# A change to a kernel

A Trainium2 kernel in raw Bass. Each change is traced through the code before it is run; then its result is given, and at the end why.

## The inputs

The reference program's inputs, by name, type and shape:

~~~text
x: float32 [1250, 1024]
src: int32 [20000]
dst: int32 [20000]
L0_gnn_W: float32 [1024, 1024]
L0_gnn_b: float32 [1024]
L0_mix_Wq: float32 [1024, 1024]
L0_mix_bq: float32 [1024]
L0_mix_Wk: float32 [1024, 1024]
L0_mix_bk: float32 [1024]
L0_mix_Wv: float32 [1024, 1024]
L0_mix_bv: float32 [1024]
L0_mix_Wo: float32 [1024, 1024]
L0_mix_bo: float32 [1024]
L0_mix_P: float32 [16, 64, 64]
L0_ffn_Wg: float32 [8, 1024, 128]
L0_ffn_Wu: float32 [8, 1024, 128]
L0_ffn_Wd: float32 [8, 128, 1024]
L0_ffn_Wr: float32 [1024, 8]
L0_ffn_temperature: float32 [1]
~~~

## The kernel

This version passes the check below. Parts that the changes do not touch are left out, as marked.

~~~python
from contextlib import ExitStack
import concourse.bass as bass
import numpy as np
from concourse import mybir
F32 = mybir.dt.float32
F32R = mybir.dt.float32r
F16 = mybir.dt.float16
I32 = mybir.dt.int32
ALU = mybir.AluOpType
ACT = mybir.ActivationFunctionType
AX_X = mybir.AxisListType.X
RMAX = bass.bass_isa.ReduceOp.max
P = 128
N = 1250
D = 1024
NT = (N + P - 1) // P
NP = NT * P
KC = D // P
W = D // 2
BANK = 512
HD = 64
E_EDGES = 20000
NCH = (E_EDGES + 4 * P - 1) // (4 * P) * 4
NEXP = 8
# ... lines 25 to 31 left out
NWIN = NP // WIN
# ... lines 33 to 39 left out
HALF = NT // 2
# ... lines 41 to 60 left out
    for hf in range(2):
# ... lines 62 to 72 left out
    for hf in range(2):
# ... lines 74 to 84 left out
OS = OH + 40960
# ... lines 86 to 89 left out
def gps_layer(nc, x, src, dst, wk_nat, wq_nat, pbd, bk_col, bq_col, wv_pan, bv, wh_pan, bh, wo_t, bo,
              wgu_pan, wd_pan, wr_t, temp, out):
    ctx = ExitStack()
    with ctx:
        def at(name, shape, dt, off):
            return nc.alloc_sbuf_tensor_at(name, shape, dt, offset=off)
        def sem(name):
            return ctx.enter_context(nc.semaphore(name))
# ... lines 98 to 109 left out
        mr_d = dram("mr_d", [2, P, KC, W])
        mt_d = dram("mt_d", [4, 2, P, 4, W])
        c_d = dram("c_d", [NT, P, NP])
# ... lines 113 to 117 left out
        (ident, wr, wrs, zlog, wexp, dis, vscale, tmp_t, flag, degi, lnw, stats0, bqf) = lay_out((
            ("ident", [P, P], F32), ("wr", [P, KC * NEXP], F32), ("wrs", [P, KC, 2 * NEXP], F32R),
            ("zlog", [P, NT * NEXP], F32), ("wexp", [P, NT * NEXP], F32), ("dis", [P, NT], F32),
            ("vscale", [P, NT], F32), ("tmp_t", [P, 2], F32), ("flag", [P, 1], I32), ("degi", [P, 2], F32),
            ("lnw", [P, 2, 20], F32), ("stats0", [P, NT, 12], F32), ("bqf", [P, KC], F32)), OC, TOP)
# ... lines 123 to 164 left out
        mixR = [at(f"mix{k}R", [P, W], F32, OS + 8192 + 2048 * k) for k in range(4)]
        mixL = [at(f"mix{k}L", [P, W], F32R, OS + 8192 + 2048 * k) for k in range(4)]
        mixH = at("mixH", [P, W], F32R, OS)
        own = at("own", [P, 4, P], F32, OS + 2048)
# ... lines 169 to 175 left out
        cR = [at(f"cR{k}", [P, NT, P], F32, off) for k, off in enumerate(coff)]
        cL = [at(f"cL{k}", [P, NT, P], F32R, off) for k, off in enumerate(coff)]
        cH = [at(f"cH{k}", [P, NT, P], F32R, off + 5120) for k, off in enumerate(coff)]
        xz = [[at(f"xz{h}{k}", [P, W], F32, OS + 8192 * h + 2048 * k) for k in range(2)] for h in range(2)]
# ... lines 180 to 186 left out
        guR = at("guR", [P, 2, 2, KC, P], F32, OW1)
        guL = at("guL", [P, 2, 2, KC, P], F32R, OW1)
        guH = at("guH", [P, 2, 2, KC, P], F32R, OW1 + 16384)
# ... lines 190 to 194 left out
        wdH = [at(f"wd{q}H", [P, 4, W], F32R, off) for q, off in enumerate(
            (OW0, OW0 + 16384, OH, OH + 16384, OX + 20480, OW1, OW1 + 16384))]
        wdL = [at(f"wd{q}L", [P, 4, W], F32R, off) for q, off in enumerate(
            (OW0 + 8192, OW0 + 24576, OH + 8192, OH + 24576, OX + 28672, OW1 + 8192, OW1 + 24576))]
        hx_off = ((OS, OS + 8192, OS + 4096), (OS + 2048, OS + 6144, OX + 36864))
        hxH = [[at(f"hx{s}{k}H", [P, 4, P], F32R, off) for k, off in enumerate(hx_off[s])] for s in range(2)]
        hxL = [[at(f"hx{s}{k}L", [P, 4, P], F32R, off + 2048) for k, off in enumerate(hx_off[s])] for s in range(2)]
# ... lines 202 to 212 left out
        def by4(rows):
            return rows.rearrange("q (k n) -> q k n", k=4)
# ... lines 215 to 230 left out
        def ob(d):
            first, last, room = next(load for load in O_LOADS if load[0] <= d < load[1])
            room += d - first
            return ob_few[:, room, :] if room < 4 else ob_many[:, room - 4, :] if room < 12 else ob_fifth[:]
        def ob_in(d):
            n = next(n for n, load in enumerate(O_LOADS) if load[0] <= d < load[1])
            return in_o[O_LANDING[n]], 16 * O_LANDING[:n + 1].count(O_LANDING[n]) + (16, 16, 16, 16, 112, 96)[O_LANDING[n]]
        def x1_rows(hf, t):
            if hf == 0 and t < HALF:
                return by4(rows4[:, t, :] if t < 4 else row5[:])
            return tokens(0, hf, t)
        def room(s, d):
            if s:
                return by4(ob(d))
            return x1_rows(*down_out(d))
        def room_in(s, d):
            if s:
                return ob_in(d)
# ... lines 249 to 255 stand in the diff
        def bank(b, n=BANK):
            return ps[:, b * BANK:b * BANK + n]
        def job_bank(name):
            return bank(2 + JOB[name] % 3)
        def t1_bank(t, h):
            return bank(6 + h if t == 1 else h)
        PAIR = ((0, 1), (5, 6), (2, 3), (4, 7))
        D_BANK = (0, 1, 5, 6, 2, 3, 4, 7)
        def down_bank(group, r):
            return bank(D_BANK[(group * HALF + r) % 8])
# ... lines 266 to 277 left out
        m_st = [sem(f"m_st{k}") for k in range(2)]
        in_bh = sem("in_bh")
        deg_way = sem("deg_way")
# ... lines 281 to 287 stand in the diff
        in_wb = [sem(f"in_wb{k}") for k in range(2)]
        in_gu = [[sem(f"in_gu{k}_{g}") for g in range(2)] for k in range(2)]
        in_d = [sem(f"in_d{k}") for k in range(2)]
        wd_st = [sem(f"wd_st_{part}") for part in ("hi", "lo")]
# ... lines 292 to 334 left out
        c_own = sem("c_own")
# ... lines 336 to 342 left out
        t2_done = sem("t2_done")
        x2h = sem("x2h")
        x2l = sem("x2l")
# ... lines 346 to 352 left out
        gu_hi = sem("gu_hi")
        gu_lo = sem("gu_lo")
# ... lines 355 to 358 left out
        wd_mix = sem("wd_mix")
        wd_hi = sem("wd_hi")
        wd_lo = sem("wd_lo")
# ... lines 362 to 393 left out
        def _(sp):
# ... lines 395 to 448 left out
            for t in range(NT):
                for w in WINDOWS.get(NT + t, ()):
# ... lines 451 to 473 left out
            def store_m(g, h):
# ... lines 475 to 479 left out
                sp.dma_start(mr_d[h, :, g, :], mR[:, k % 2, :]).then_inc(m_st[k % 2], 16)
# ... lines 481 to 513 left out
            sp.wait_ge(*made(("q", 23)))
            load_panel(1, wh_pan[1])
            for p in range(2):
# ... lines 517 to 533 stand in the diff
                    source = mt_d[q - 2, part] if 2 <= q < 6 else m_d[q // 6, part, :, blocks, :]
                    sp.dma_start((mwH, mwL)[part][q % 2][:].bitcast(F32), source).then_inc(in_w[0][2 * (q % 2) + part], 16)
            def load_q(t):
                sp.wait_ge(*made(("h", 1, t)))
                cols = slice(t * P, (t + 1) * P)
# ... lines 539 to 571 stand in the diff
                sp.dma_start(room(0, d), by4(source)).then_inc(room_in(0, d)[0], 16)
            def load_c(i):
                t, before = i % NT, C_BEFORE[i]
# ... lines 575 to 577 left out
                sp.dma_start(cR[C_ROOM[i]][:], c_d[:, :, t * P:(t + 1) * P].rearrange("c q r -> q c r"))\
# ... lines 579 to 581 left out
            sp.wait_ge(wd_st[0], 256)
            sp.wait_ge(wd_st[1], 256)
            sp.dma_start(rows4[:], x[0:4, :, 0:W].rearrange("t q n -> q t n")).then_inc(in_o[4], 16)
            load_row(4)
            for q in range(2, 7):
                sp.wait_ge(d_mm, HALF * (q - 1))
                load_mix_panel(q)
# ... lines 589 to 592 left out
            sp.wait_ge(own_st, 160)
# ... lines 594 to 603 left out
            def store_sums(i):
                hf, t = i // NT, i % NT
                sp.wait_ge(a_dr, i + 1)
                sp.dma_start(by4(x1_d[t][:, hf * W:(hf + 1) * W]), x1_rows(hf, t)).then_inc(x1_st[t % 4], 16)
            def load_gu(e):
# ... lines 609 to 611 left out
                for g in range(2):
                    source = wgu_pan[e // 4, g].rearrange("q (k n) -> q k n", n=W)[:, :, e % 4 * P:(e % 4 + 1) * P]
                    sp.dma_start(guR[:, p, g], source).then_inc(in_gu[p][g], 16)
# ... lines 615 to 639 left out
            def load_down(k, rows_half, cols_half, landing):
                source = wd_pan[cols_half].rearrange("q (k n) -> q k n", n=W)[:, 4 * rows_half:4 * rows_half + 4, :]
                sp.dma_start(wdq[k][:], source).then_inc(in_d[landing // 5], 16)
            def store_down(k, part):
                sp.wait_ge((wd_hi, wd_lo)[part], 16 + k + 1)
                sp.dma_start(wd_d[MADE[k] - 2, part], (wdH, wdL)[part][1][:].bitcast(F32)).then_inc(wd_st[part], 16)
# ... lines 646 to 648 left out
            def make_panels(n):
# ... lines 650 to 657 left out
                if n == 8:
                    store_down(1, 1)
                    sp.wait_ge(wd_st[0], 256 + 32)
# ... lines 661 to 669 left out
                if n == 14:
# ... lines 671 to 673 left out
                    sp.wait_ge(wd_st[1], 256 + 80)
# ... lines 675 to 692 left out
            sp.wait_ge(wd_st[0], 256 + 80)
# ... lines 694 to 719 left out
        def _(pool):
            pool.memset(ident[:], 0.0).then_inc(ident_ok, 1)
            pool.wait_ge(ident_ok, 1)
            pool.affine_select(out=ident[:], in_=ident[:], compare_op=ALU.not_equal, fill=1.0, base=0,
# ... lines 724 to 758 left out
            for w in range(NWIN):
# ... lines 760 to 762 left out
                pool.tensor_tensor(acc[:], acc[:], cw[:, w % 3, :], ALU.add).then_inc(acc_step, 1)
# ... lines 764 to 774 left out
            for j in range(24):
# ... lines 776 to 780 left out
                    pool.wait_ge(dg_max, 1)
                    pool.partition_all_reduce(degi[:, 1:2], degi[:, 0:1], P, RMAX).then_inc(dg_max, 1)
                if j in (15, 17, 19, 21):
# ... lines 784 to 796 stand in the diff
                for n in range(4 * k, 4 * k + 4):
                    room_of = MIX_MADE[n % 4][0]
                    pool.wait_ge(wd_mix, 4 * k + 4)
# ... lines 800 to 805 stand in the diff
                pool.wait_ge(u_ok, 2 * HALF * s + (0, HALF, 0)[g] + r + 1)
                earlier = u3(s, r) if g == 1 else u2[s][:, r]
                pool.tensor_tensor(room(s, d), room(s, d), earlier, ALU.add).then_inc(o_sum, 1)
            for d in range(HALF, 2 * NT):
                add_earlier(0, d)
            def add_bias(d):
                pool.wait_ge(d_dr, d + 1)
                pool.tensor_tensor(room(0, d), room(0, d), by4(bob[:, W:D]), ALU.add).then_inc(x_in[1], 1)
# ... lines 814 to 825 left out
            def gu_low(e):
                p = e % 2
                for g in range(2):
                    pool.wait_ge(gu_hi, 2 * e + g + 1)
                    pool.tensor_tensor(guL[:, p, g], guR[:, p, g], guH[:, p, g].bitcast(F32), ALU.subtract)\
                        .then_inc(gu_lo, 1)
            def mixed_panel(k):
                first, second, target, op = ((0, 1, 1, ALU.subtract), (1, 2, 1, ALU.add), (0, 1, 0, ALU.subtract),
                                             (0, 1, 1, ALU.subtract))[k]
                if k != 2:
                    pool.wait_ge(in_d[0], 256 + 16 * (2, 3, 3, 4)[k])
                pool.tensor_tensor(wdq[target][:], wdq[first][:], wdq[second][:], op).then_inc(wd_mix, 1)
            def panel_low(k):
                source, high, low = ((0, 1, 1), (1, 1, 1), (1, 1, 1), (0, 1, 1), (1, 1, 1), (1, 0, 0), (3, 1, 1))[k]
                pool.wait_ge(wd_hi, 16 + k + 1)
                if 1 <= k < 5:
                    pool.wait_ge(wd_st[1], 256 + 16 * k)
                if k:
                    pool.wait_ge(wd_mix, 16 + (0, 1, 2, 3, 4, 4, 4)[k])
                pool.tensor_tensor(wdL[low][:], wdq[source][:], wdH[high][:].bitcast(F32), ALU.subtract).then_inc(wd_lo, 1)
# ... lines 846 to 870 left out
        def _(act):
# ... lines 872 to 885 left out
            def x_hi(t, h):
                act.wait_ge(t1_done, 2 * t + h + 1)
                act.activation(xnH[:, 4 * h:4 * h + 4, t * P:(t + 1) * P],
                               t1_bank(t, h).rearrange("q (k n) -> q k n", k=4), ACT.Copy).then_inc(xh_done, 1)
            def panel_hi(k, piece, use):
                kcs = slice(2 * piece, 2 * piece + 2)
                act.wait_ge(in_w[k][piece], 16 * use)
                act.activation(wH[k][:, kcs, :], wR[k][:, kcs, :], ACT.Copy).then_inc(pan_hi, 1)
            def fold_high(f, kc):
                name = ("fold", f, kc)
                act.wait_ge(*made(name))
                act.activation(wH[(1, 1, 0, 1)[f]][:, kc, :], job_bank(name), ACT.Copy).then_inc(fold_hi, 1)
# ... lines 898 to 912 left out
            for t in range(NT):
# ... lines 914 to 920 left out
                if t == 1:
                    act.wait_ge(bias_mm, 1)
                    folded = bank(5, 2 * KC).rearrange("q (c k) -> q k c", k=2)
                    act.activation(bkf[:], folded[:, 0, :], ACT.Copy).then_inc(bias_ev, 1)
                    act.activation(bqf[:], folded[:, 1, :], ACT.Copy, scale=1.0 / HD ** 0.5).then_inc(bias_ev, 1)
                if t == 2:
                    act.wait_ge(bias_mm, 2)
                    act.activation(fbr[:], bank(5)[0:KC, P:2 * P], ACT.Copy).then_inc(bias_ev, 1)
                if 1 <= t <= KC:
                    fold_high(0, t - 1)
            def window_out(w):
# ... lines 932 to 935 left out
                act.activation(cw[:, w % 3, :], bank(6 + w % 2, SRCG), ACT.Copy).then_inc(win_out, 1)
# ... lines 937 to 940 left out
            for s in range(NT, 4 * NT):
# ... lines 942 to 946 left out
                for w in WINDOWS.get(s, ()):
# ... lines 948 to 962 left out
            def wo_high(g):
# ... lines 964 to 966 left out
                act.activation(woH[g % 2][:], woR[g % 2][:], ACT.Copy).then_inc(wo_hi, 1)
            def m_high(g, h):
# ... lines 969 to 972 left out
                act.activation(mH[:, k % 2, :], job_bank(name), ACT.Copy).then_inc(m_hi, 1)
            for j in range(24):
                if j == 0:
# ... lines 976 to 980 left out
                    act.activation(kvH[:, 0:4, :], kvF0[:], ACT.Copy).then_inc(kv_hi, 1)
                    act.wait_ge(kvf, 4)
                    act.activation(kvH[:, 4:8, :], kvF1[:], ACT.Copy).then_inc(kv_hi, 1)
# ... lines 984 to 998 left out
            def h_high(hf, t):
# ... lines 1000 to 1002 left out
                act.activation(target, source, ACT.Copy, scale=dis[:, t:t + 1]).then_inc(h_hi, 1)
            for c in range(3):
                act.wait_ge(q_st[c], 16 * KC)
# ... lines 1006 to 1012 stand in the diff
                act.activation(mixH[:], mixR[MIX_MADE[n % 4][0]][:], ACT.Copy).then_inc(wd_hi, 1)
            def token_high(s, i):
                q, r = divmod(i, HALF)
                if q in (0, 1, 4) and s == 0:
                    act.wait_ge(in_q[q // 4], 32 * HALF)
# ... lines 1018 to 1024 left out
                if s == 0 and i == 0:
                    act.wait_ge(own_st, 160)
                    act.wait_ge(wd_st[0], 256)
                    act.wait_ge(wd_lo, 16)
                if s == 0 and i == 1:
                    act.wait_ge(wd_st[1], 256)
# ... lines 1031 to 1034 left out
                if i >= 3:
                    act.wait_ge(d_mm, 7 * HALF * s + i - 2)
                act.activation(hxH[s][i % 3][:], hx_source(s, i), ACT.Copy).then_inc(hx_hi, 1)
# ... lines 1038 to 1053 stand in the diff
                    first_product_out(0, i - 3)
            def count_high(i):
                k = C_ROOM[i]
                act.wait_ge(in_c[i % 4], 16 * (i // 4 + 1))
                act.activation(cH[k][:], cR[k][:], ACT.Copy).then_inc(c_hi, 1)
            def x2_hi(t, h):
                act.wait_ge(t2_done, 2 * t + h + 1)
# ... lines 1061 to 1067 stand in the diff
            def ln2_out(t):
                act.wait_ge(x1s, NT + X2_STEPS * (t + 1))
                if t >= 2:
                    act.wait_ge(t2_done, 2 * (t - 1))
# ... lines 1072 to 1099 stand in the diff
                if k == 0:
                    act.wait_ge(c_lo, 2 * NT)
                act.wait_ge(a_done, 2 * NT)
                act.activation(zTs[:, first * P:last * P], bank((4, 7, 4)[k])[0:2 * NEXP, 0:(last - first) * P],
                               ACT.Copy).then_inc(z_out, 1)
            z_evac(0)
            z_evac(1)
# ... lines 1107 to 1113 stand in the diff
                act.wait_ge(gate_mm, n + 1)
                if n >= 2:
                    act.wait_ge(prod_step, 2 * (n - 2) + 2)
                act.activation(sil[:, n % 2, 0:cols], bank(PAIR[n % 4][0], cols), ACT.Silu).then_inc(silu_done, 1)
            def panel_high(k):
                source, target = ((0, 1), (1, 1), (1, 1), (0, 1), (1, 1), (1, 0), (3, 1))[k]
                if k == 0:
                    act.wait_ge(in_d[0], 256 + 32)
                elif k == 5:
                    act.wait_ge(in_d[0], 256 + 80)
                elif k == 6:
                    act.wait_ge(in_d[1], 16)
                else:
                    act.wait_ge(wd_mix, 16 + k)
                if k in (1, 3, 4):
                    act.wait_ge(wd_st[0], 256 + 16 * k)
                if k == 6:
                    act.wait_ge(wd_st[0], 256 + 80)
                if k:
                    act.wait_ge(wd_lo, 16 + (k if k < 6 else 5))
                act.activation(wdH[target][:], wdq[source][:], ACT.Copy).then_inc(wd_hi, 1)
# ... lines 1135 to 1140 left out
            act.activation(wT[:], bank(4)[0:NT * NEXP, 0:P], ACT.Copy).then_inc(wT_out, 1)
            gate(0)
            for n in range(24):
                e, c = n // 3, n % 3
# ... lines 1145 to 1151 stand in the diff
                    token_high(1, n - 20)
            for i in range(2, 7 * HALF):
                token_high(1, i)
# ... lines 1155 to 1157 left out
        def _(dve):
# ... lines 1159 to 1163 left out
            def refine(value, y, t, out_y, step, s):
# ... lines 1165 to 1168 left out
                dve.tensor_scalar(t, t, -0.5, 1.5, ALU.mult, ALU.add).then_inc(step, 1)
# ... lines 1170 to 1172 left out
            def refine_row(value, y, t, out_y, step, s):
                dve.tensor_scalar(t, y, y, value, ALU.mult, ALU.mult).then_inc(step, 1)
                dve.wait_ge(step, s + 1)
                dve.tensor_scalar(t, t, -0.5, 1.5, ALU.mult, ALU.add).then_inc(step, 1)
# ... lines 1177 to 1179 left out
            def ln1_stats(t):
# ... lines 1181 to 1187 left out
                dve.tensor_scalar(st[:, 14:15], st[:, 13:14], EPS, None, ALU.add).then_inc(ln_step, 1)
# ... lines 1189 to 1204 left out
            def v_out(hf, t):
# ... lines 1206 to 1211 left out
                dve.tensor_tensor(vst[:, t, :], job_bank(name), bvb[:], ALU.add).then_inc(ev, 1)
            def k_out(hf, t):
# ... lines 1214 to 1219 left out
                dve.tensor_tensor(ktmp[:, t % 2, :], job_bank(name), kbb[:], ALU.add).then_inc(ev, 1)
# ... lines 1221 to 1330 left out
            def kv_out(hf):
# ... lines 1332 to 1335 left out
                for k in range(2):
                    own = slice(k * HD, (k + 1) * HD)
                    dve.tensor_copy(target[own, :, own], bank(5, 4 * HD).rearrange("q (g m) -> q g m", g=4)[own, :, :])\
                       .then_inc(kvf, 1)
            for s in range(NT, 4 * NT):
# ... lines 1341 to 1344 left out
                for portion in PORTIONS.get(s, ()):
# ... lines 1346 to 1368 left out
            for j in range(24):
# ... lines 1370 to 1373 left out
                if j == 0:
                    for hf in range(2):
                        own = slice(4 * hf, 4 * hf + 4)
                        dve.wait_ge(kv_hi, hf + 1)
                        dve.tensor_tensor(kvL[:, own, :], (kvF0, kvF1)[hf][:], kvH[:, own, :].bitcast(F32), ALU.subtract)\
                           .then_inc(kv_lo, 1)
                if j == 1:
                    dve.wait_ge(deg_mm, 1)
                    dve.tensor_scalar(drow[:], bank(6)[0:4, 0:SRCG], 1.0, None, ALU.add).then_inc(dg, 1)
# ... lines 1383 to 1392 left out
            def h_out(hf, t):
# ... lines 1394 to 1397 left out
                dve.tensor_tensor(htmp[:, t % 2, :], job_bank(name), bhb[:, hf * W:(hf + 1) * W], ALU.add)\
                   .then_inc(ev, 1)
            def h_low(hf, t):
                dve.wait_ge(h_hi, hf * NT + t + 1)
                if hf == 0:
                    low, high, source = hL0[:, t, :], hH0[:, t, :], htmp[:, t % 2, :]
                else:
                    cols = slice(t * P, (t + 1) * P)
                    low, high = xnL[:, 0:4, cols], xnH[:, 0:4, cols]
                    source = htmp[:, t % 2, :].rearrange("q (k n) -> q k n", k=4)
                dve.scalar_tensor_tensor(out=low, in0=source, scalar=dis[:, t:t + 1], in1=high.bitcast(F32),
                                         op0=ALU.mult, op1=ALU.subtract).then_inc(h_lo, 1)
            def token_low(s, i):
                dve.wait_ge(hx_hi, 7 * HALF * s + i + 1)
# ... lines 1412 to 1417 stand in the diff
            def third_sum(s, r):
                dve.tensor_tensor(tokens(s, 0, r + HALF), tokens(s, 0, r), tokens(s, 0, r + HALF), ALU.subtract).then_inc(hs, 1)
            def fourth_sum(s, r):
                dve.tensor_tensor(tokens(s, 1, r), tokens(s, 1, r), hs2[s][:, r], ALU.subtract).then_inc(hs, 1)
            def result(s, d, group):
# ... lines 1423 to 1426 left out
                dve.tensor_tensor(room(s, d), by4(down_bank(group, d % HALF)), room(s, d), ALU.add).then_inc(d_dr, 1)
            def product_out(s, j):
# ... lines 1429 to 1434 left out
                elif q == 2:
                    dve.wait_ge(p1_out, HALF * s + r + 1)
                    dve.tensor_tensor(u2[s][:, r], by4(down_bank(1, r)), u2[s][:, r], ALU.add).then_inc(u_ok, 1)
                elif q == 3:
                    dve.wait_ge(u_ok, 2 * HALF * s + r + 1)
                    dve.tensor_tensor(u3(s, r), by4(down_bank(2, r)), u2[s][:, r], ALU.add).then_inc(u_ok, 1)
# ... lines 1441 to 1459 left out
            for hf in range(2):
                for t in range(NT):
                    if hf and t == NT - 1:
                        token_low(0, 0)
# ... lines 1464 to 1470 stand in the diff
                dve.wait_ge(d_dr, t + 1)
                dve.tensor_tensor(x1_rows(0, t), x1_rows(0, t), by4(bob[:, 0:W]), ALU.add).then_inc(x_in[0], 1)
            def add_sums(i):
# ... lines 1474 to 1476 left out
                dve.scalar_tensor_tensor(out=x1_rows(hf, t), in0=by4(bank(5 + i % 2)), scalar=dis[:, t:t + 1],
                                         in1=x1_rows(hf, t), op0=ALU.mult, op1=ALU.add).then_inc(a_dr, 1)
# ... lines 1479 to 1482 left out
            def ln2(t):
# ... lines 1484 to 1487 left out
                dve.tensor_scalar(st[:, 14:15], st[:, 13:14], EPS, None, ALU.add).then_inc(x1s, 1)
# ... lines 1489 to 1495 left out
            def x2_low(t):
                for h in range(2):
                    dve.wait_ge(x2h, 2 * t + h + 1)
                    if h:
                        dve.wait_ge(x1_st[t % 4], 16 * (X1_HALVES[t % 4] + t // 4 + 1))
# ... lines 1501 to 1520 stand in the diff
                rs[0] += 1
                dve.wait_ge(rt, rs[0])
# ... lines 1523 to 1529 left out
            sums = bank(7, 2 * NT * NEXP).rearrange("q (t k e) -> q t k e", t=NT, k=2)
            route(dve.tensor_copy(by_tile(zlog[:]), sums[:, :, 0, :]))
            route(dve.tensor_tensor(by_tile(zlog[:]), by_tile(zlog[:]), sums[:, :, 1, :], ALU.add))
# ... lines 1533 to 1535 left out
            route(dve.tensor_scalar(r_inh, r_inh, 1.0, None, ALU.add))
            route(dve.reciprocal(r_inh, r_inh))
            route(dve.tensor_scalar(r_dist, r_inh, CENTER, None, ALU.subtract))
            route(dve.tensor_scalar(r_c, r_inh, -1.0, CENTER, ALU.mult, ALU.add))
# ... lines 1540 to 1545 left out
            route(dve.tensor_reduce(r_s, by_tile(r_w), AX_X, ALU.add))
# ... lines 1547 to 1551 left out
            for k in range(2):
# ... lines 1553 to 1557 left out
                if k == 0:
                    route(dve.tensor_copy(r_mask, r_eq))
                    route(dve.scalar_tensor_tensor(out=r_c, in0=r_eq, scalar=-2.0, in1=r_c, op0=ALU.mult,
                                                   op1=ALU.add))
            route(dve.tensor_tensor(r_mask, r_mask, r_eq, ALU.add))
            route(dve.tensor_tensor(r_fb, r_fb, r_mask, ALU.mult))
            def normalise(m):
                route(dve.tensor_reduce(r_s, by_tile(m), AX_X, ALU.add))
# ... lines 1566 to 1570 left out
            route(dve.tensor_scalar(r_none, r_none, -1.0, 1.0, ALU.mult, ALU.add))
            route(dve.tensor_tensor(by_tile(r_w), by_tile(r_w), spread(r_none), ALU.mult))
            route(dve.tensor_tensor(r_w, r_w, r_fb, ALU.add))
# ... lines 1574 to 1576 left out
            def product(n):
# ... lines 1578 to 1583 left out
                dve.tensor_tensor(prd[:, n % 2, 0:cols], bank(PAIR[n % 4][1], cols), wB[n % 2][:, 0:cols], ALU.mult)\
# ... lines 1585 to 1598 left out
        def _(pe):
# ... lines 1600 to 1602 left out
            def transposes(t):
                pe.wait_ge(xn_done, t + 1)
                for h in range(2):
# ... lines 1606 to 1609 left out
                    for k in range(4):
                        kc = 4 * h + k
                        mm = pe.transpose(t1_bank(t, h)[:, k * P:(k + 1) * P], xn[:, t % 2, kc * P:(kc + 1) * P], ident[:])
                    mm.then_inc(t1_done, 1)
# ... lines 1614 to 1616 left out
            def rows(name, t, w, ready=None):
                free_bank(name)
                target, cols = job_bank(name), slice(t * P, (t + 1) * P)
                for kc in range(KC):
# ... lines 1621 to 1626 left out
                    mm = pe.matmul(target, xnL[:, kc, cols], wH[w][:, kc, :], start=False, stop=(kc == KC - 1))
                mm.then_inc(mm_done, 1)
            def fold(f, kc):
# ... lines 1630 to 1632 left out
                for g in range(4):
                    mm = pe.matmul(job_bank(name)[:, g * P:(g + 1) * P], foldin[:, n % 2, g, :],
                                   pbd_s[:, f % 2 * 4 + g, :], start=True, stop=True)
                mm.then_inc(mm_done, 1)
            def folded_biases():
                pe.wait_ge(in_const, 48)
                for c in range(KC):
                    mm = pe.matmul(bank(5)[:, 2 * c:2 * c + 2], pbd_s[:, c, :], bkq[:, :, c], start=True, stop=True)
                mm.then_inc(bias_mm, 1)
            def folded_row():
                pe.wait_ge(bias_ev, 2)
                pe.transpose(bank(5)[0:KC, P:2 * P], bkf[:], ident[:]).then_inc(bias_mm, 1)
            def chunk_windows():
                pe.wait_ge(edge_step, EDGE_MIN)
                for a, m in enumerate((d5F, dmin)):
                    pe.transpose(bank(6)[:, 2 * a * P:2 * a * P + P], m[:, 0:P], ident[:])
                    mm = pe.transpose(bank(6)[0:NCH - P, 2 * a * P + P:2 * a * P + 2 * P], m[:, P:NCH], ident[:])
                mm.then_inc(range_mm, 1)
            def window_chunks():
                pe.wait_ge(edge_step, EDGE_IN)
                for j in range(2):
                    for a in range(2):
                        col = (2 * j + a) * P
                        mm = pe.transpose(bank(7)[0:NWIN, col:col + P], cx[:, a, j, :], ident[:])
                mm.then_inc(range_mm, 1)
            def range_row():
                pe.wait_ge(edge_step, EDGE_PAIR)
                pe.wait_ge(bias_ev, 3)
                for j in range(2):
                    mm = pe.matmul(bank(5)[0:1, j * NWIN:(j + 1) * NWIN], first2[:, j:j + 1], ident[0:NWIN, 0:NWIN],
                                   start=True, stop=True)
                mm.then_inc(range_mm, 1)
            def products(t, terms, kcs):
                target, cols = job_bank(("v", 0, t)), slice(t * P, (t + 1) * P)
                for x_half, w_half in terms:
                    for kc in kcs:
# ... lines 1669 to 1677 left out
                        mm = pe.matmul(target, (xnH if x_half == "h" else xnL)[:, kc, cols],
                                       (wH if w_half == "H" else wL)[0][:, kc, :],
                                       start=((x_half, w_half, kc) == ("h", "H", 0)), stop=last)
                        if last:
                            mm.then_inc(mm_done, 1)
# ... lines 1683 to 1739 left out
            def kv(hf, t):
# ... lines 1741 to 1743 left out
                for g in range(4):
                    for k in range(2):
                        head = slice(g * P + k * HD, g * P + (k + 1) * HD)
                        mm = pe.matmul(bank(5)[k * HD:(k + 1) * HD, g * HD:(g + 1) * HD], vst[:, t, head],
                                       ktmp[:, t % 2, head], start=(t == 0 and g == 0), stop=(t == NT - 1 and g == 3),
                                       tile_position=(0, k * HD))
                mm.then_inc(kv_done, 1)
# ... lines 1751 to 1767 left out
            def columns(name, m, c, w):
# ... lines 1769 to 1771 left out
                for kc in range(KC):
                    pe.matmul(target, wH[w][:, kc, block_cols], xnH[:, kc, first:last], start=(kc == 0), stop=False)
                    pe.matmul(target, wH[w][:, kc, block_cols], xnL[:, kc, first:last], start=False, stop=False)
                    mm = pe.matmul(target, wL[w][:, kc, block_cols], xnH[:, kc, first:last], start=False,
                                   stop=(kc == KC - 1))
                mm.then_inc(mm_done, 1)
# ... lines 1778 to 1787 left out
            def degrees():
                pe.wait_ge(acc_step, NWIN)
                pe.matmul(bank(6)[0:4, 0:SRCG], qmask[:], acc[:], start=True, stop=True).then_inc(deg_mm, 1)
# ... lines 1791 to 1827 left out
            def seven_products(s, q, r):
# ... lines 1829 to 1833 left out
                elif r == 0 and q < 2:
                    pe.wait_ge(wd_lo, 16 + 6 + q)
# ... lines 1836 to 1840 left out
                for k in range(4):
                    hi, lo = hxH[s][i % 3][:, k, :], hxL[s][i % 3][:, k, :]
                    high, low = panel_hi[:, k, :], panel_lo[:, k, :]
                    pe.matmul(target, hi, high, start=(opens and k == 0), stop=False, skip_group_check=not opens)
                    pe.matmul(target, hi, low, start=False, stop=False, skip_group_check=not opens)
                    mm = pe.matmul(target, lo, high, start=False, stop=(k == 3), skip_group_check=not opens)
                mm.then_inc(d_mm, 1)
            def aggregate(i):
                hf, k = i // NT, C_ROOM[i]
                def h_rows(high, c):
                    if hf == 0:
                        return (hH0 if high else hL0)[:, c, :]
                    return (xnH if high else xnL)[:, 0:4, c * P:(c + 1) * P]
                target = bank(5 + i % 2) if hf == 0 else bank(5 + i % 2).rearrange("q (k n) -> q k n", k=4)
# ... lines 1855 to 1867 left out
                for c in range(NT):
                    mm = pe.matmul(target, cH[k][:, c, :], h_rows(False, c), start=False, stop=(c == NT - 1))
                mm.then_inc(a_done, 1)
# ... lines 1871 to 1881 stand in the diff
                cols, n = slice(first * P, last * P), (last - first) * P
                target = bank((4, 7, 4)[k])
                pe.wait_ge(x2l, 2 * last)
# ... lines 1885 to 1888 left out
                for kc in range(KC):
                    pe.matmul(target[0:2 * NEXP, 0:n], wrs[:, kc, :], x2H(kc)[:, cols], start=(kc == 0), stop=False)
                    mm = pe.matmul(target[0:NEXP, 0:n], wrs[:, kc, 0:NEXP], x2L(kc)[:, cols], start=False,
                                   stop=(kc == KC - 1))
                mm.then_inc(z_mm, 1)
            def logits(k):
                first, last = ((0, 4), (4, 7), (7, 10))[k]
                pe.wait_ge(z_out, 2 if k == 0 else k + 1)
                for t in range(first, last):
                    mm = pe.transpose(bank(7)[:, 2 * t * NEXP:2 * (t + 1) * NEXP], zTs[:, t * P:(t + 1) * P],
                                      ident[0:2 * NEXP, 0:2 * NEXP])
                mm.then_inc(zs_mm, 1)
# ... lines 1901 to 1911 left out
            def expert(n, g):
                e, c = n // 3, n % 3
                p, (first, last) = e % 2, CHUNKS[c]
                target = bank(PAIR[n % 4][g], last - first)
# ... lines 1916 to 1920 left out
                for kc in range(KC):
                    high, low = guH[:, p, g, kc, :], guL[:, p, g, kc, :]
                    pe.matmul(target, high, x2H(kc)[:, first:last], start=(kc == 0), stop=False)
                    pe.matmul(target, high, x2L(kc)[:, first:last], start=False, stop=False)
                    mm = pe.matmul(target, low, x2H(kc)[:, first:last], start=False, stop=(kc == KC - 1))
                mm.then_inc((gate_mm, up_mm)[g], 1)
            router(0)
            router(1)
            pe.wait_ge(a_dr, 2 * NT)
            x2_transposes(NT - 1)
            expert(0, 0)
            logits(0)
            router(2)
            logits(1)
            expert(0, 1)
# ... lines 1936 to 1940 left out
            pe.transpose(bank(4)[0:NT * NEXP, 0:P], wexp[:], ident[:]).then_inc(wT_mm, 1)
# ... lines 1942 to 1971 left out
def kernel(**inputs):
# ... lines 1973 to 1977 left out
    for k, a in enumerate(_layouts(np, **{name: np.asarray(a) for name, a in inputs.items()})):
# ... lines 1979 to 1985 left out
~~~

## The check

Each version is built for the chip and then run in the instruction-level simulator with its race detector on. The run must end, and the outputs must be finite and agree with the reference within bounds. A version can fail by a data race, a semaphore race, a deadlock, NaN or inf, wrong values, a read of memory that it has not written, or a refusal by the build. The simulator fills memory that was never written with NaN and refuses most reads of bytes that still belong to an earlier tile. The race detector takes semaphore waits and drains, with what follows from them, as order. Queue order serves between TensorE's matmuls and transposes, except in the row-tile case below; on another engine it does not order a compute instruction's write after an earlier compute instruction's read, whatever the distance. It also counts as data races, when nothing orders them, two engines on one PSUM bank and 32-partition quadrant, reads included; two matmuls from different row tiles of one tiling mode into one bank and quadrant; and two Pool instructions in which different Q7 cores both read or both write the same 16 partitions, the cores being counted from each operand's start partition. A wait on an engine's compute instruction covers its earlier compute instructions. Most reads of SBUF or PSUM bytes last written under another tensor's name are refused, padding included.

## Change 1, to the kernel above

~~~diff
--- before.py
+++ after.py
@@ -249,7 +249,7 @@
             g, r = divmod(d, HALF)
             return ((in_o[4], 32), (in_o[5], 80), (in_o[4], 112), (in_o[r], 16) if r < 4 else (in_o[5], 96))[g]
         MADE = (6, 3, 2, 5, 4, 0, 1)
-        MIX_MADE = ((1, 3), (0, 2), (2, 4), (3, 5))
+        MIX_MADE = ((1, 3), (3, 5), (0, 2), (2, 4))
         def down_out(d):
             return (0, d) if d < NT else (1, (d - HALF) % NT)
         ps = nc.alloc_psum_tensor("ps", [P, 8 * BANK], F32)
@@ -281,7 +281,8 @@
         in_q = [sem(f"in_q{k}") for k in range(2)]
         in_c = [sem(f"in_c{k}") for k in range(4)]
         in_bo = sem("in_bo")
-        in_own = sem("in_own")
+        in_own = [sem(f"in_own{k}") for k in range(4)]
+        in_mix = [sem(f"in_mix{k}") for k in range(4)]
         own_st = sem("own_st")
         x1_st = [sem(f"x1_st{k}") for k in range(4)]
         wx_st = sem("wx_st")
@@ -517,17 +518,10 @@
                 sp.wait_ge(m_st[p], 48 * KC)
             for c in range(3):
                 sp.wait_ge(q_st[c], 16 * KC)
-            def load_mix_blocks(k):
-                if k:
-                    sp.wait_ge(wd_st[1], 64 * k)
-                for j, (h, g) in enumerate(((0, k), (1, k), (0, k + 4), (1, k + 4))):
-                    sp.dma_start(mixR[j][:], mr_d[h, :, g, :]).then_inc(in_d[0], 16)
-            def store_mix_block(n):
-                k, (j, q) = n // 4, MIX_MADE[n % 4]
-                sp.wait_ge(wd_hi, n + 1)
-                sp.dma_start(mt_d[q - 2, 0, :, k, :], mixH[:].bitcast(F32)).then_inc(wd_st[0], 16)
-                sp.wait_ge(wd_lo, n + 1)
-                sp.dma_start(mt_d[q - 2, 1, :, k, :], mixL[j][:].bitcast(F32)).then_inc(wd_st[1], 16)
+            def load_mix_block(k, j):
+                sp.dma_start(mixR[j][:], mr_d[j % 2, :, k + j // 2 * 4, :]).then_inc(in_mix[j], 16)
+            def load_own(t):
+                sp.dma_start(own[:, t % 4, :], c_d[t, :, t * P:(t + 1) * P]).then_inc(in_own[t % 4], 16)
             def load_mix_panel(q):
                 blocks = slice(0 if q == 0 else 4, 4 if q == 0 else 8)
                 for part in range(2):
@@ -539,33 +533,36 @@
                 for k in range(2):
                     sp.dma_start(qR[k][:, :, cols], qT_d[4 * k:4 * k + 4, :, cols].rearrange("k q n -> q k n"))\
                       .then_inc(in_q[t // HALF], 16)
-            def own_counts(k, load):
-                for t in range(4 * k, min(4 * k + 4, NT)):
-                    counts = c_d[t, :, t * P:(t + 1) * P]
-                    if load:
-                        sp.dma_start(own[:, t % 4, :], counts).then_inc(in_own, 16)
-                    else:
-                        sp.wait_ge(c_own, t + 1)
-                        sp.dma_start(counts, own[:, t % 4, :]).then_inc(own_st, 16)
             for w in range(NWIN - 3, NWIN):
                 sp.wait_ge(c_st[w % 3], 16 * (w // 3 + 1))
-            for k in range(3):
-                if k:
-                    sp.wait_ge(own_st, 64 * k)
-                own_counts(k, True)
-                load_mix_blocks(k)
-                own_counts(k, False)
-                for n in range(4 * k, 4 * k + 4):
-                    store_mix_block(n)
+            for j in (3, 1, 0, 2):
+                load_mix_block(0, j)
+            for t in range(4):
+                load_own(t)
+            for n in range(16):
+                k, (j, q) = n // 4, MIX_MADE[n % 4]
+                sp.wait_ge(wd_hi, n + 1)
+                sp.dma_start(mt_d[q - 2, 0, :, k, :], mixH[:].bitcast(F32)).then_inc(wd_st[0], 16)
+                if n % 4 and k < 3:
+                    sp.wait_ge(wd_st[1], 16 * n)
+                    load_mix_block(k + 1, MIX_MADE[n % 4 - 1][0])
+                if 1 <= n <= NT - 4:
+                    sp.wait_ge(own_st, 16 * n)
+                    load_own(n + 3)
+                sp.wait_ge(wd_lo, n + 1)
+                sp.dma_start(mt_d[q - 2, 1, :, k, :], mixL[j][:].bitcast(F32)).then_inc(wd_st[1], 16)
+                if n < NT:
+                    sp.wait_ge(c_own, n + 1)
+                    sp.dma_start(c_d[n, :, n * P:(n + 1) * P], own[:, n % 4, :]).then_inc(own_st, 16)
+                if n % 4 == 3 and k < 3:
+                    sp.wait_ge(wd_st[1], 16 * (n + 1))
+                    load_mix_block(k + 1, j)
             sp.wait_ge(*made(("h", 0, NT - 1)))
-            for q in range(2):
-                load_mix_panel(q)
-            load_mix_blocks(3)
-            for n in range(12, 16):
-                store_mix_block(n)
-                load_q(n - 12)
-            for t in range(4, NT):
+            load_mix_panel(0)
+            for t in range(NT - 1):
                 load_q(t)
+            load_mix_panel(1)
+            load_q(NT - 1)
             def load_row(d):
                 hf, t = down_out(d)
                 source = x[t][:, hf * W:(hf + 1) * W]
@@ -784,13 +781,10 @@
                     panel_lo(0, ((j - 15) // 2,))
             panel_lo(1)
             for k in range(4):
-                if k < 3:
-                    pool.wait_ge(in_own, 16 * min(4 * k + 4, NT))
-                for t in range(4 * k, min(4 * k + 4, NT)):
-                    pool.tensor_tensor(own[:, t % 4, :], own[:, t % 4, :], ident[:], ALU.add).then_inc(c_own, 1)
-                pool.wait_ge(in_d[0], 64 * (k + 1))
                 for n, (first, second, target, op) in enumerate(((3, 1, 1, ALU.subtract), (1, 0, 0, ALU.add),
                                                                  (3, 0, 3, ALU.subtract), (2, 0, 2, ALU.subtract))):
+                    for j in ((3, 1), (0,), (), (2,))[n]:
+                        pool.wait_ge(in_mix[j], 16 * (k + 1))
                     if n in (1, 2):
                         pool.wait_ge(wd_mix, 4 * k + n)
                     pool.tensor_tensor(mixR[target][:], mixR[first][:], mixR[second][:], op).then_inc(wd_mix, 1)
@@ -800,6 +794,9 @@
                     pool.wait_ge(wd_hi, n + 1)
                     pool.tensor_tensor(mixL[room_of][:], mixR[room_of][:], mixH[:].bitcast(F32), ALU.subtract)\
                         .then_inc(wd_lo, 1)
+                    if n < NT:
+                        pool.wait_ge(in_own[n % 4], 16 * (n // 4 + 1))
+                        pool.tensor_tensor(own[:, n % 4, :], own[:, n % 4, :], ident[:], ALU.add).then_inc(c_own, 1)
             def add_earlier(s, d):
                 g, r = d // HALF - 1, d % HALF
                 pool.wait_ge(*room_in(s, d))
@@ -1006,7 +1003,7 @@
             for p in range(2):
                 act.wait_ge(m_st[p], 48 * KC)
             def mix_high(n):
-                act.wait_ge(wd_mix, 4 * (n // 4) + (1, 2, 4, 3)[n % 4])
+                act.wait_ge(wd_mix, 4 * (n // 4) + (1, 3, 3, 4)[n % 4])
                 if n:
                     act.wait_ge(wd_lo, n)
                     act.wait_ge(wd_st[0], 16 * n)
@@ -1038,16 +1035,18 @@
             def first_product_out(s, r):
                 act.wait_ge(d_mm, 7 * HALF * s + r + 1)
                 act.activation(u2[s][:, r], by4(down_bank(0, r)), ACT.Copy).then_inc(p1_out, 1)
+            MIX_AT = {3: (0, 1), 4: (2, 3), 6: (4,), 7: (5, 6), 8: (7,), 9: (8,), 10: (9, 10), 11: (11,), 12: (12,),
+                      13: (13, 14), 14: (15,)}
             for hf in range(2):
                 for t in range(NT):
                     if hf == 0 and t < 4:
                         panel_hi(1, t, 1)
-                    if 3 <= NT * hf + t < 19:
-                        mix_high(NT * hf + t - 3)
                     if hf and t == NT - 1:
                         token_high(0, 0)
                         token_high(0, 1)
                     h_high(hf, t)
+                    for n in MIX_AT.get(NT * hf + t, ()):
+                        mix_high(n)
             for i in range(2, 7 * HALF):
                 token_high(0, i)
                 if 3 <= i < 3 + HALF:
@@ -1061,7 +1060,7 @@
                 if h:
                     act.wait_ge(x1_st[t % 4], 16 * X1_HALVES[t % 4])
                 target = (x2H0[:, :, t * P:(t + 1) * P], xnH[:, 4:8, t * P:(t + 1) * P])[h]
-                act.activation(target, bank(2 + h).rearrange("q (k n) -> q k n", k=4), ACT.Copy).then_inc(x2h, 1)
+                act.activation(target, by4(bank(2 * (t % 2) + h)), ACT.Copy).then_inc(x2h, 1)
             def ln2_sqrt(t):
                 act.wait_ge(x1s, NT + X2_STEPS * t + 3)
                 act.activation(lnw[:, t % 2, 15:16], lnw[:, t % 2, 14:15], ACT.Sqrt).then_inc(ln_sqrt, 1)
@@ -1072,28 +1071,28 @@
                 for h in range(2):
                     act.activation(by4(xz[h][t % 2]), x1_rows(h, t), ACT.Identity, scale=lnw[:, t % 2, 18:19],
                                    bias=lnw[:, t % 2, 19:20]).then_inc(x2n, 1)
-            def gu_high(e):
+            def gu_high(e, g):
                 p = e % 2
-                for g in range(2):
-                    act.wait_ge(in_gu[p][g], 16 * (e // 2 + 1))
-                    act.activation(guH[:, p, g], guR[:, p, g], ACT.Copy).then_inc(gu_hi, 1)
+                act.wait_ge(in_gu[p][g], 16 * (e // 2 + 1))
+                act.activation(guH[:, p, g], guR[:, p, g], ACT.Copy).then_inc(gu_hi, 1)
             count_high(0)
             count_high(1)
             for i in range(2 * NT):
                 t = i - NT
-                if t >= 3:
-                    for h in range(2):
-                        x2_hi(t - 3, h)
+                if t >= 2:
+                    x2_hi(t - 2, 0)
+                if t >= 0:
+                    ln2_sqrt(t)
+                if t >= 2:
+                    x2_hi(t - 2, 1)
                 if i + 2 < 2 * NT:
                     count_high(i + 2)
+                if t >= NT - 3 and t < NT - 1:
+                    gu_high(0, t - NT + 3)
                 if t >= 0:
-                    ln2_sqrt(t)
                     ln2_out(t)
-                if t == NT - 2:
-                    gu_high(0)
-            for t in (NT - 3, NT - 2):
-                for h in range(2):
-                    x2_hi(t, h)
+            for h in range(2):
+                x2_hi(NT - 2, h)
             def z_evac(k):
                 first, last = ((0, 4), (4, 7), (7, 10))[k]
                 act.wait_ge(z_mm, k + 1)
@@ -1107,7 +1106,8 @@
             for h in range(2):
                 x2_hi(NT - 1, h)
             z_evac(2)
-            gu_high(1)
+            for g in range(2):
+                gu_high(1, g)
             def gate(n):
                 c = n % 3
                 cols = CHUNKS[c][1] - CHUNKS[c][0]
@@ -1145,7 +1145,8 @@
                 if n + 1 < 24:
                     gate(n + 1)
                 if c == 2 and e + 2 < NEXP:
-                    gu_high(e + 2)
+                    for g in range(2):
+                        gu_high(e + 2, g)
                 if n in (3, 4, 7, 9, 12, 15, 16):
                     panel_high((3, 4, 7, 9, 12, 15, 16).index(n))
                 if n in (20, 21):
@@ -1412,6 +1413,8 @@
                 dve.tensor_tensor(hxL[s][i % 3][:], hx_source(s, i), hxH[s][i % 3][:].bitcast(F32), ALU.subtract)\
                    .then_inc(hx_lo, 1)
             def first_sums(s, r):
+                if s == 0:
+                    dve.wait_ge(in_q[1], 32 * HALF)
                 dve.tensor_tensor(hs1[s][:, r], tokens(s, 0, r + HALF), tokens(s, 1, r + HALF), ALU.add).then_inc(hs, 1)
                 dve.wait_ge(hs, 4 * HALF * s + 2 * r + 1)
                 dve.tensor_tensor(hs2[s][:, r], hs1[s][:, r], tokens(s, 0, r), ALU.subtract).then_inc(hs, 1)
@@ -1464,7 +1467,6 @@
                         token_low(0, 1)
                     h_out(hf, t)
                     h_low(hf, t)
-            dve.wait_ge(in_q[1], 32 * HALF)
             seven_products(0)
             def add_bias(t):
                 dve.wait_ge(in_bo, 16)
@@ -1501,20 +1503,20 @@
                     cols = slice(t * P, (t + 1) * P)
                     low = (x2L0[:, :, cols], xnL[:, 4:8, cols])[h]
                     high = (x2H0[:, :, cols], xnH[:, 4:8, cols])[h]
-                    dve.tensor_tensor(low, bank(2 + h).rearrange("q (k n) -> q k n", k=4), high.bitcast(F32),
+                    dve.tensor_tensor(low, by4(bank(2 * (t % 2) + h)), high.bitcast(F32),
                                       ALU.subtract).then_inc(x2l, 1)
             add_bias(0)
             for i in range(2 * NT):
                 t = i - NT
-                if t >= 3:
-                    x2_low(t - 3)
                 add_sums(i)
                 if i + 1 < NT:
                     add_bias(i + 1)
                 sum_stats(i)
                 if t >= 0:
                     ln2(t)
-            for t in range(NT - 3, NT):
+                if t >= 2:
+                    x2_low(t - 2)
+            for t in range(NT - 2, NT):
                 x2_low(t)
             def route(ins):
                 ins.then_inc(rt, 1)
@@ -1871,11 +1873,11 @@
             def x2_transposes(t):
                 for h in range(2):
                     pe.wait_ge(x2n, 2 * t + h + 1)
-                    if t:
-                        pe.wait_ge(x2l, 2 * (t - 1) + h + 1)
+                    if t >= 2:
+                        pe.wait_ge(x2l, 2 * (t - 2) + h + 1)
                     for k in range(4):
                         kc = 4 * h + k
-                        mm = pe.transpose(bank(2 + h)[:, k * P:(k + 1) * P], xz[h][t % 2][:, k * P:(k + 1) * P], ident[:])
+                        mm = pe.transpose(bank(2 * (t % 2) + h)[:, k * P:(k + 1) * P], xz[h][t % 2][:, k * P:(k + 1) * P], ident[:])
                     mm.then_inc(t2_done, 1)
             def router(k):
                 first, last = ((0, 4), (4, 7), (7, 10))[k]
~~~

### Trace

1. The diff, hunk by hunk.
- `MIX_MADE` is reordered to rooms 1, 3, 0, 2.
- `in_own` becomes four semaphores, and `in_mix` is new with four.
- SP: `load_mix_blocks` and `store_mix_block` are replaced by `load_mix_block` and `load_own`. The block loads increment `in_mix[j]` in place of `in_d[0]`.
- SP: `own_counts` goes, a 16-step loop interleaves loads and stores, and `load_q` and `load_mix_panel` are reordered.
- Pool: waits move to `in_mix` and `in_own[n % 4]`, and the own-count addition follows each low part.
- ACT: `mix_high` thresholds become (1, 3, 3, 4), placed by `MIX_AT`.
- ACT: `x2_hi` reads `bank(2 * (t % 2) + h)`, `gu_high` takes g, and the LN2 loop is reordered.
- DVE: the `in_q[1]` wait moves into `first_sums`, `x2_low` uses the alternating banks, and the loop is reordered.
- PE: `x2_transposes` alternates bank pairs and waits on tile t-2.

2. Does the new `MIX_MADE` order read finished rooms? For k=0 the Pool ops are room 3-1 into 1 (`wd_mix` 1), 1+0 into 0 (2), 3-0 into 3 (3) and 2-0 into 2 (4). `mix_high(0)` reads room 1 at 1, `mix_high(1)` room 3 at 3, `mix_high(2)` room 0 at 3, and `mix_high(3)` room 2 at 4. Each value exists by then. For k=3 the thresholds are 13, 15, 15, 16, and the Pool reaches 16. This closes.

3. Do the reloads overwrite a room too early? At n=1 SP has `wd_hi` 2, so `wd_mix` is at least 3 and room 1's Pool readers are done. `wd_st[1] >= 16` means store 0 from `mixL[1]` has landed, since store 1 of that part is not yet issued. Room 1 is then reloaded. At n=2 room 3 is free after `wd_st[1] >= 32`. At n=3 `wd_hi` 4 implies `wd_mix` 4, so the last mixing subtraction that reads room 0 is done, and `wd_st[1] >= 48` covers the store from it. Room 2 follows at `wd_st[1] >= 64`. At n=15 `k < 3` is false, so nothing is reloaded. These close.

4. Own counts: four loads give each `in_own[j]` 16. At n=1 SP waits `own_st >= 16` and loads tile 4 into slot 0, whose store 0 is complete. The last is n=6, loading tile 9 into slot 1 after `own_st` 96. Stores run n=0..9, total 160, matching `act.wait_ge(own_st, 160)`. The Pool waits `in_own[n % 4]` for 16, then 32, then 48 at n=8 and 9: slot 0 receives tiles 0, 4, 8 and slot 1 receives 1, 5, 9. This closes.

5. Could the early stores deadlock with ACT? `MIX_AT` lists n=0..15 once each, in increasing order. `mix_high(n)` needs `wd_lo` n and `wd_st[0]` 16n, both produced from step n-1 without later ACT work. `wd_st` still totals 256 on each part, so the later `256 + ...` waits on `wd_st` hold. No cycle is visible there.

6. What of the semaphore that the block loads used to raise? The removed line is `sp.dma_start(mixR[j][:], mr_d[h, :, g, :]).then_inc(in_d[0], 16)`. It ran four times in each of four calls, 16 x 16 = 256. The replacement increments `in_mix[j]`, so those 256 leave `in_d[0]`.

7. Who waits on `in_d[0]` afterwards? `load_down` raises `in_d[landing // 5]` by 16. Landings 0 to 4 raise entry 0, giving 80. The last consumer in `panel_high(5)` waits `256 + 80`, exactly the old total of removed loads plus five landings. The unchanged lines still read `act.wait_ge(in_d[0], 256 + 32)` for panel 0, and `pool.wait_ge(in_d[0], 256 + 16 * (2, 3, 3, 4)[k])` for `mixed_panel`. With the block increments gone, panel 0 needs 288 and entry 0 tops out at 80. No printed new line adds to it. Calls to `load_down` are in left-out lines, but the constants match five landings and leave no spare 256.

8. Consequence: ACT calls `panel_high(0)` in the expert loop at n=3, after gate 4, and stops there. Later gates never issue, so SiLU outputs and their products stop. The Pool stops at `mixed_panel(0)` as well. The Trainium skill on hangs lists unsatisfiable semaphore waits as a usual cause. The run cannot end, whatever the schedule.

9. PSUM banks: tiles t even now use banks 0 and 1, odd tiles 2 and 3. `x2_transposes(t)` waits `x2l` 2(t-2)+h+1, so reuse between tiles is ordered. Tile 8 sits in banks 0 and 1. After `x2_transposes(9)`, whose waits are `x2n` 20 and `x2l` 16, PE issues `expert(0, 0)` into `bank(PAIR[0][0])`, bank 0. ACT reads bank 0 in `x2_hi(8, 0)` after `ln2_out(9)`, and DVE reads it in `x2_low(8)`, raising `x2l` 17. Router(1) only required 14; router(2) with 20 comes after. The skill's PSUM page says same bank and quadrant access by two engines is a collision. Lines 1916 to 1920 of `expert` are left out and could hold a wait; the printed ones do not order it. This is a possible race, earlier in time than step 8.

10. Remaining places. `first_sums` waits `in_q[1]` 32 x 5 = 160, still raised ten times by `load_q`, and `load_q(NT - 1)` comes before the waits on `d_mm`. `gu_high(0, 0)` and `(0, 1)` run at t=7 and 8, before `expert(0, 0)` needs them. ACT's `x2_hi(t - 2, ...)` follows `ln2_out(t - 2)`, and `x2_low` follows `ln2(t)`, so no cycle shows.

11. Weighing: the `in_d[0]` waits cannot be met on any schedule, since 80 never reaches 288. The bank 0 overlap rests on unprinted waits and is the second candidate, as a data race. The forecast is that the run hangs with ACT and Pool waiting on `in_d[0]`.

Verdict before the run: it deadlocks (chance of passing: 3 in 100).

### Result

The version failed with a data race.

~~~text
PsumBankConflict: PSUM bank conflict (core 0): PE WRITE(ps) and the earlier Activation READ(ps) both use PSUM bank 0, partitions 0-31, and nothing orders them: the earlier instruction is Activation instruction #351 and engine PE is only synchronized with Activation instructions through #350.
Prior Instruction I-2517 : ACT Activation wait:S[t2_done]>=17 out=[dt.float32r@x2H0_174_set+1024:[[5120, 128], [1280, 4], [1, 128]]] in=[dt.float32@ps_set:[[4096, 128], [1, 512]], 0, 1, 0] func=ActivationFunctionType.Copy  update:S[x2h]++1
Current Instruction I-13007 :  PE Matmult wait:S[gu_lo]>=1 out=[dt.float32@ps_set:[[4096, 128], [1, 512]]] in=[dt.float32r@x2H0_174_set:[[5120, 128], [1, 512]], dt.float32r@guH_182_set:[[4096, 128], [1, 128]]] start_tensor_calc=True stop_tensor_calc=False tile_size=(128, 128) tile_position=(0, 0) 
~~~

## Trying a fix

Step 9 found this: Activation #351, `x2_hi(8, 0)` after `t2_done` 17, reads bank 0 while `expert(0, 0)`'s Matmult writes it, and PE has synchronized only through #350. PE must wait for `x2l` 17, which covers both readers. Steps 6 and 7's stale 256 offsets also need removal.

~~~diff
--- before.py
+++ after.py
@@ -831,5 +831,5 @@
                                              (0, 1, 1, ALU.subtract))[k]
                 if k != 2:
-                    pool.wait_ge(in_d[0], 256 + 16 * (2, 3, 3, 4)[k])
+                    pool.wait_ge(in_d[0], 16 * (2, 3, 3, 4)[k])
                 pool.tensor_tensor(wdq[target][:], wdq[first][:], wdq[second][:], op).then_inc(wd_mix, 1)
             def panel_low(k):
@@ -1119,7 +1119,7 @@
                 source, target = ((0, 1), (1, 1), (1, 1), (0, 1), (1, 1), (1, 0), (3, 1))[k]
                 if k == 0:
-                    act.wait_ge(in_d[0], 256 + 32)
+                    act.wait_ge(in_d[0], 32)
                 elif k == 5:
-                    act.wait_ge(in_d[0], 256 + 80)
+                    act.wait_ge(in_d[0], 80)
                 elif k == 6:
                     act.wait_ge(in_d[1], 16)
@@ -1931,4 +1931,5 @@
             pe.wait_ge(a_dr, 2 * NT)
             x2_transposes(NT - 1)
+            pe.wait_ge(x2l, 2 * (NT - 2) + 1)
             expert(0, 0)
             logits(0)
~~~

`x2l` 17 follows DVE's read of bank 0, and DVE first waits for `x2h` 17, so both readers precede the write. Neither needs `expert(0, 0)`, so no cycle arises. Bank 1 and tile 9's banks follow `router(2)`'s wait for 20. The lowered `in_d[0]` counts of 32, 48, 64 and 80 match the remaining landings. The main risk is a left-out wait that still counts from 256, or another later fault. Chance of passing: 83 in 100.

The patched version passed the check.

The run bears out the wait for `x2l` 17: the reported race is gone, the lowered `in_d[0]` counts were met, and the run ended. The patched version was not run on a chip. It cures the fault. No run tested the `in_d[0]` edits alone. `expert(0, 0)` can no longer overlap ACT's or DVE's read of tile 8, half 0; the alternating banks stay. The printed lines show no other place to mend.

## Why change 1 failed

The rule is the check's: two engines may not touch one PSUM bank and quadrant unordered. Before the change these lines were protected twice: x2 tiles used only banks 2 and 3, and `x2_transposes(9)` waited for the low parts of tile 8.

The second fault's rule is that a wait must count only increments that some instruction still makes.

A chip would be exposed to the race too: the Trainium skill's PSUM page says such overlap raises `PSUM_COLLISION` and colliding reads mostly get wrong data. Whether the timings overlap there was not run.

The trace in hindsight. Step 11 went wrong. It called the hang first because "80 never reaches 288" and left the bank 0 overlap as "the second candidate". Step 9 had already found the reported pair and had noted that it comes "earlier in time than step 8". `expert(0, 0)` precedes every `panel_high` call, and `panel_high(0)` is reached only at n=3. The run was stopped at the race before that wait mattered.

Step 9 leaned on a possible wait inside `expert`. The printed change itself weakened the `x2_transposes` wait from tile t-1 to t-2 and moved tiles into bank 0, a strong reason to rank the race first.

The arithmetic of steps 6 and 7 agrees with the printed code: increments worth 256 left `in_d[0]`, with waits unchanged. That hang was never seen in a run, since the patched version removes it together with the race; that no left-out line makes up the 256 remains likely.

To carry over. When a change spreads transposes over more PSUM banks and relaxes the reuse wait by a tile, check the next phase's first write to each new bank against the readers of the last tile in that bank. When a race and a hang are found and the race's instructions are reached first, forecast the race.
